# A change to a kernel

A Trainium2 kernel in raw Bass. Each change is traced through the code before it is run; then its result is given, and at the end why.

## The inputs

From the reference program:

~~~python
kernel_name = 'mk_cond_seq_d1_seqx_r4_7ba63e'
_drawn_inputs = setup_inputs
def setup_inputs(seed: int=0):
    np.random.seed(seed)
    _w = jnp.asarray
    def _rec_inputs():
        import jax
        import jax.numpy as jnp
        _rk = jax.random.key(seed)
        x = -0.0003482 + 1 * jax.random.normal(jax.random.fold_in(_rk, 1), (32, 256, 288), jnp.float32)
        _lenS = 256 - jax.random.randint(jax.random.fold_in(_rk, 7), (32,), 0, max(1, 256 // 4) + 1, jnp.int32)
        _lenS2 = 256 - jax.random.randint(jax.random.fold_in(_rk, 8), (32,), 0, max(1, 256 // 4) + 1, jnp.int32)
        cond_1152 = 0.00257642 + 1.0011 * jax.random.normal(jax.random.fold_in(_rk, 11), (32, 288), jnp.float32)
        return (x, cond_1152)
    x, cond_1152 = _rec_inputs()
    def _L0_cond_setup():
        import jax, jax.numpy as jnp
        import numpy as np
        from jax.scipy.linalg import expm
        N, D, COND_DIM = (288, 64, 288)
        B, T = (16, 256)
        def _rotation(cond, W, b):
            v = jax.nn.silu(cond) @ W.T + b
            iu, ju = jnp.triu_indices(D, k=1)
            A = jnp.zeros((cond.shape[0], D, D), dtype=v.dtype)
            A = A.at[:, iu, ju].set(v).at[:, ju, iu].set(-v)
            return expm(A)
        key = jax.random.key(seed)
        k1, k2, k3, k4, k5 = jax.random.split(key, 5)
        x = jax.random.normal(k1, (B, T, N), dtype=jnp.float32)
        cond = jax.random.normal(k2, (B, COND_DIM), dtype=jnp.float32)
        P = jax.random.normal(k3, (N, D), dtype=jnp.float32)
        n_skew = D * (D - 1) // 2
        bound = 1.0 / np.sqrt(COND_DIM)
        W = jax.random.uniform(k4, (n_skew, COND_DIM), minval=-bound, maxval=bound, dtype=jnp.float32)
        b = jax.random.uniform(k5, (n_skew,), minval=-bound, maxval=bound, dtype=jnp.float32)
        return {'x': x, 'cond': cond, 'P': P, 'W': W, 'b': b}
    _L0_cond_all = _L0_cond_setup()
    _L0_cond_in = {k: v for k, v in _L0_cond_all.items() if k in ('P', 'W', 'b')}
    del _L0_cond_all
    return {'x': x, 'cond_1152': cond_1152, 'L0_cond_P': _L0_cond_in['P'], 'L0_cond_W': _L0_cond_in['W'], 'L0_cond_b': _L0_cond_in['b']}
def setup_inputs(seed=0):
    import zlib
    import numpy as np
    out = dict(_drawn_inputs(seed))
    spreads = {}
    factors = {}
    for name, (base, spread) in spreads.items():
        noise = np.random.default_rng([zlib.crc32(name.encode()), seed]).standard_normal(out[name].shape)
        drawn = base * np.exp(spread * noise) if base else spread * noise
        out[name] = jnp.asarray(drawn.astype(out[name].dtype))
    for name, factor in factors.items():
        out[name] = (out[name] * factor).astype(out[name].dtype)
    return out
~~~

## The kernel

This version passes the check below. Parts that the changes do not touch are left out, as marked.

~~~python
from contextlib import ExitStack
import concourse.bass as bass
from concourse import mybir
F32 = mybir.dt.float32
F32R = mybir.dt.float32r
BF16 = mybir.dt.bfloat16
I32 = mybir.dt.int32
ALU = mybir.AluOpType
ACT = mybir.ActivationFunctionType
AX = mybir.AxisListType
NB = 32
T = 256
N = 288
D = 64
NC = 3
KC = N // NC
GB = 2
NG = NB // GB
BT = GB * T
NQ = NB // 2
PG = 4
NPG = NQ // PG
Q = 32
JH = Q // 2
IDLE_START, IDLE_G, IDLE_N0, IDLE_N, IDLE_S, IDLE_F = 20, 4, 3, 1, 1, 6
LEVELS = 3
EXTRA = 10
NORM_LIMIT = 21.0
NEWTON = 6
SWEEPS = 12
GENERAL_NEWTON = 24
NEWTON_TOL = 1e-4
SIGN_MARGIN = 256.0
C2, C3, C4, C5, C6 = 0.0416666571657677, 0.00138887393400706, 2.479333172713527e-05, 2.734932968796656e-07, 1.8413557053625046e-09
S1, S2, S3, S4, S5 = 0.166666591359001, 0.008333188068671657, 0.00019832099913381806, 2.7302947877662567e-06, 2.1809401449776777e-08
def rotation_kernel(nc, xb, cond, pc, pt, wd, bd, out):
    with ExitStack() as ctx:
        def sb(name, shape, dt=F32):
            return ctx.enter_context(nc.sbuf_tensor(name, shape, dt))
        def sem(name):
            return ctx.enter_context(nc.semaphore(name))
        x = sb("x", [KC, NG, NC, BT])
        def at_room(*tensors):
            with ExitStack() as room:
                return [room.enter_context(nc.sbuf_tensor(name, shape, dt)) for name, shape, dt in tensors]
        wq, xs = at_room(("wq", [KC + 1, NC, JH, 4 * Q], F32), ("xs", [KC, 2, NC, 2, BT], F32R))
        pair = [128, NQ, 2, D]
        bdz, bdz2, zz, r1, sc, zb = at_room(
            ("bdz", [128, NQ, 128], F32), ("bdz2", [128, NQ, 128], F32),
            ("zz", pair, F32), ("r1", pair, F32), ("sc", pair, F32), ("zb", pair, F32))
        zz_flat, r1_flat = (t[:, :, :, :].rearrange("p q k d -> p (q k d)") for t in (zz, r1))
        v1, v2, tri1, tri2 = (zz_flat[:, k:k + 512].rearrange("p (q j) -> p q j", q=NQ) for k in range(0, 2048, 512))
        tri3, tri4 = (r1_flat[:, k:k + 512].rearrange("p (q j) -> p q j", q=NQ) for k in range(0, 1024, 512))
        fh, em, tmp, fl, ys = at_room(
            ("fh", [128, NB, 2, D], F32R), ("em", [128, NQ, D], F32), ("tmp", [KC, 2, BT], F32),
            ("fl", [128, NB, 2, D], F32R), ("ys", [128, 2, 2, BT], F32R))
# ... lines 57 to 71 left out
        onesm = sb("onesm", [128, 128])
        upm = sb("upm", [128, Q])
        lom = sb("lom", [128, Q])
        ups = sb("ups", [128, Q])
        los = sb("los", [128, Q])
# ... lines 77 to 87 left out
        ul = sb("ul", [D, 2 * D])
# ... lines 89 to 102 left out
        vsq = sb("vsq", [128, JH, NB])
        vss = sb("vss", [128, NB])
        cnt = sb("cnt", [128, 1])
        nfac = sb("nfac", [128, 1])
        fac = sb("fac", [128, 1])
        more = sb("more", [1, 1], I32)
        bdb = sb("bdb", [128, NQ, 128])
        wst = sb("wst", [128, 2, BT], F32R)
        ps = [ctx.enter_context(nc.psum_tensor(f"ps{i}", [128, 512], F32)) for i in range(8)]
        pq = ps[0:2]
        py = ps[2:4]
        pe_ = ps[4:8]
        out_banks = (pe_[0], pe_[1], pq[0]), (pq[1], pe_[2], pe_[3])
        p_in, pt_in, c_in = sem("p_in"), sem("pt_in"), sem("c_in")
        w_in = [sem(f"w_in{i}") for i in range(4)]
        b_in = sem("b_in")
        x_in = [sem("x_in0"), sem("x_in1")]
# ... lines 120 to 124 left out
        dv = sem("dv")
        g_ps, gdiag, groot = sem("g_ps"), sem("gdiag"), sem("groot")
        qr_mm, qr_sb = sem("qr_mm"), sem("qr_sb")
        y_mm, y_sb = sem("y_mm"), sem("y_sb")
        v_mm, b_sb = sem("v_mm"), sem("b_sb")
        vsq_done, vss_sb, vss_mm, v1_sb, v2_sb = sem("vsq_done"), sem("vss_sb"), sem("vss_mm"), sem("v1_sb"), sem("v2_sb")
        fac_sb = sem("fac_sb")
        p_hi, p_lo, x_hi, x_lo_pool, x_lo_dve = sem("p_hi"), sem("p_lo"), sem("x_hi"), sem("x_lo_pool"), sem("x_lo_dve")
        bd0, bdz_clear = sem("bd0"), sem("bdz_clear")
        flags = sem("flags")
        st_mm, st_sb = sem("st_mm"), sem("st_sb")
        ex_mm = sem("ex_mm")
        ex_act, ex_dve, ex_pool = sem("ex_act"), sem("ex_dve"), sem("ex_pool")
# ... lines 138 to 142 left out
        y_hi, y_lo_dve, y_lo_pool = sem("y_hi"), sem("y_lo_dve"), sem("y_lo_pool")
        w_mm, w_hi, w_lo = sem("w_mm"), sem("w_hi"), sem("w_lo")
        o_mm, o_dve, o_act, o_pool = sem("o_mm"), sem("o_dve"), sem("o_act"), sem("o_pool")
# ... lines 146 to 148 left out
        def _(sp):
            sp.dma_start(pcs[:, :, :], pc).then_inc(p_in, 16)
            sp.dma_start(pts[:, :], pt).then_inc(pt_in, 16)
            sp.dma_start(cnd[:, :, :], cond).then_inc(c_in, 16)
            sp.dma_start(x[:, 0, :, :], xb[0, :, :, :]).then_inc(x_in[0], 16)
            sp.dma_start(x[:, 1, :, :], xb[1, :, :, :]).then_inc(x_in[1], 16)
            sp.dma_start(wq[KC:KC + 1, 0, :, :], bd).then_inc(b_in, 16)
            WQ = JH // 4
            for k in range(4):
                for r in range(2):
                    g = 2 + 2 * k + r
                    sp.wait_ge(x_in[r], 16 * (k + 1))
                    sp.dma_start(x[:, g, :, :], xb[g, :, :, :]).then_inc(x_in[r], 16)
                sp.dma_start(wq[0:KC, :, k * WQ:(k + 1) * WQ, :], wd[:, :, k * WQ:(k + 1) * WQ, :]).then_inc(w_in[k], 16)
            for k in range(4, NG // 2 - 1):
                for r in range(2):
                    g = 2 + 2 * k + r
                    sp.wait_ge(x_in[r], 16 * (k + 1))
                    sp.dma_start(x[:, g, :, :], xb[g, :, :, :]).then_inc(x_in[r], 16)
            for g in range(NG):
                sp.wait_ge(o_dve, 2 * g + 2)
                sp.wait_ge(o_pool, g + 1)
                sp.dma_start(out[g, :, :, :], x[:, g, :, :]).then_inc(stored, 16)
            sp.wait_ge(stored, 16 * NG)
        @block.gpsimd
        def _(pool):
            n = [0]
            def link(ins):
                n[0] += 1
                ins.then_inc(pool_chain, 1)
                pool.wait_ge(pool_chain, n[0])
# ... lines 180 to 203 left out
            link(nc.gpsimd.memset(colm[:, 0:D], 1.0))
            link(nc.gpsimd.memset(colm[:, D:2 * D], 0.0))
            link(nc.gpsimd.memset(onesm[:, :], 1.0))
            nc.gpsimd.memset(silu[KC:KC + 1, :, :], 1.0).then_inc(masks, 1)
            with pool.Fori(0, NG // 2) as h:
                for r in range(2):
                    pool.wait_ge(x_hi, h * 2 + (r + 1))
                    nc.gpsimd.tensor_tensor(xs[:, r, 0:2, 1, :], x[:, bass.ds(h * 2 + r, 1), 0:2, :].rearrange("p a c t -> p (a c) t"),
                                            xs[:, r, 0:2, 0, :].bitcast(F32), ALU.subtract).then_inc(x_lo_pool, 1)
            nc.gpsimd.memset(bdb[:, :, :], 0.0).then_inc(bdz_clear, 1)
            pool.wait_ge(v_mm, 1)
            nc.gpsimd.memset(bdz[:, :, :], 0.0)
            nc.gpsimd.memset(bdz2[:, :, :], 0.0).then_inc(bdz_clear, 1)
            with pool.Fori(0, LEVELS + 1) as lv:
                for g in range(NPG):
                    qs = slice(g * PG, (g + 1) * PG)
                    pool.wait_ge(ex_dve, lv * NPG + (3 * NPG + g + 1))
                    nc.gpsimd.tensor_tensor(bdb[0:D, qs, 0:D], sc[0:D, qs, 1, :],
                                            onesm[0:D, 0:D].rearrange("p (a d) -> p a d", a=1).to_broadcast([D, PG, D]),
                                            ALU.mult).then_inc(ex_pool, 1)
            for g in range(-1, NG):
                if g % 2 == 0 and g + 1 < NG:
                    pool.wait_ge(y_hi, g + 2)
                    nc.gpsimd.tensor_tensor(ys[:, 1, 1, :], y[:, g + 1, :], ys[:, 1, 0, :].bitcast(F32),
                                            ALU.subtract).then_inc(y_lo_pool, 1)
                if g >= 1:
                    k = g - 1
                    pool.wait_ge(o_act, k + 1)
                    nc.gpsimd.tensor_tensor(x[:, k, 2, :], x[:, k, 2, :], tmp[:, k % 2, :], ALU.add).then_inc(o_pool, 1)
            pool.wait_ge(o_act, NG)
            nc.gpsimd.tensor_tensor(x[:, NG - 1, 2, :], x[:, NG - 1, 2, :], tmp[:, (NG - 1) % 2, :], ALU.add).then_inc(o_pool, 1)
        def f_twice(k):
            return pe_[k][:, :].rearrange("p (b a d) -> p b a d", b=8, a=1).to_broadcast([128, 8, 2, D])
        @block.scalar
        def _(act):
            act.wait_ge(c_in, 16)
            nc.scalar.activation(cexp[:, :, :], cnd[:, :, :], ACT.Exp, scale=-1.0).then_inc(exp_done, 1)
            act.wait_ge(gdiag, 1)
            nc.scalar.activation(small[:, 1:2], small[:, 0:1], ACT.Sqrt).then_inc(groot, 1)
            act.wait_ge(p_in, 16)
            nc.scalar.activation(phl[:, :, 0, :], pcs[:, :, :], ACT.Copy).then_inc(p_hi, 1)
            for r in range(2):
                act.wait_ge(x_in[r], 16)
                nc.scalar.activation(xs[:, r, :, 0, :], x[:, r, :, :], ACT.Copy).then_inc(x_hi, 1)
            with act.Fori(0, NG // 2 - 1) as h:
                for r in range(2):
                    act.wait_ge(y_mm, h * 2 + (r + 1))
                    nc.scalar.activation(y[:, bass.ds(h * 2 + r, 1), :].rearrange("p a t -> p (a t)"),
                                         py[r][:, :], ACT.Copy).then_inc(y_sb, 1)
                    act.wait_ge(x_in[r], h * 16 + 32)
                    nc.scalar.activation(xs[:, r, :, 0, :], x[:, bass.ds(h * 2 + (2 + r), 1), :, :].rearrange("p a c t -> p (a c) t"),
                                         ACT.Copy).then_inc(x_hi, 1)
            for g in (NG - 2, NG - 1):
                act.wait_ge(y_mm, g + 1)
                nc.scalar.activation(y[:, g, :], py[g % 2][:, :], ACT.Copy).then_inc(y_sb, 1)
            act.wait_ge(v_mm, 1)
            nc.scalar.activation(vsq[:, :, :].rearrange("p j b -> p (j b)"), pe_[0][:, :], ACT.Square).then_inc(vsq_done, 1)
            act.wait_ge(fac_sb, 1)
            act.wait_ge(v1_sb, 4)
            for h in range(2):
                nc.scalar.activation(zb[h * D:h * D + Q, :, 1, Q:D], v1[h * D + Q:(h + 1) * D, :, :], ACT.Copy,
                                     scale=fac[h * D + Q:(h + 1) * D, 0:1]).then_inc(b_sb, 1)
            act.wait_ge(v2_sb, 1)
            for h in range(2):
                nc.scalar.activation(zb[h * D + Q:(h + 1) * D, :, 1, 0:Q], v2[h * D + Q:(h + 1) * D, :, :], ACT.Copy,
# ... lines 269 to 289 left out
            def y_high(g):
                if g >= 2:
                    act.wait_ge(w_mm, g - 1)
                nc.scalar.activation(ys[:, g % 2, 0, :], y[:, g, :], ACT.Copy).then_inc(y_hi, 1)
            act.wait_ge(em_sb, 1)
            y_high(0)
            def f_high(k):
                act.wait_ge(f_mm, k + 1)
                nc.scalar.activation(fh[:, k * 8:(k + 1) * 8, :, :], f_twice(k), ACT.Copy).then_inc(f_hi, 1)
            f_high(0)
            f_high(1)
            for g in range(NG + 1):
                if g + 1 < NG:
                    y_high(g + 1)
                if g < NG:
                    act.wait_ge(w_mm, g + 1)
                    if g >= 2:
                        act.wait_ge(o_mm, 3 * (g - 1))
                    nc.scalar.activation(wst[:, g % 2, :], py[g % 2][:, :], ACT.Copy).then_inc(w_hi, 1)
                if g in (1, 2):
                    f_high(g + 1)
                if g >= 1:
                    k = g - 1
                    act.wait_ge(o_mm, 3 * k + 3)
                    if k >= 2:
                        act.wait_ge(o_pool, k - 1)
# ... lines 316 to 344 left out
        def q1_pe(mmsem):
            nc.tensor.matmul(pq[1][0:D, 0:D], pts[:, 0:D], xx[:, 0:D], start=True, stop=True)
            nc.tensor.matmul(pq[1][0:D, D:2 * D], xx[:, 0:D], pts[:, 0:D], start=True, stop=True).then_inc(mmsem, 1)
        def q1_dve(v, mmsem, k, sbsem, dvsem, base):
            v.wait_ge(mmsem, k)
            nc.vector.tensor_copy(qq[:, :], pq[1][0:D, 0:2 * D]).then_inc(dvsem, 1)
            v.wait_ge(dvsem, base + 1)
            nc.vector.tensor_tensor_reduce(out=junk[:, 0:D], in0=qq[:, 0:D], in1=ident[0:D, 0:D], scale=0.5, scalar=-0.5,
                                           op0=ALU.mult, op1=ALU.add, accum_out=qh[:, 0:1]).then_inc(dvsem, 1)
            v.wait_ge(dvsem, base + 2)
            nc.vector.memset(ul[:, :], 0.0).then_inc(sbsem, 1)
        def sweep_pe(pe, mmsem, sbsem, k):
            pe.wait_ge(sbsem, k)
            nc.tensor.matmul(pq[0][:, D:2 * D], ul[:, :], ul[:, D:2 * D], start=True, stop=True)
            nc.tensor.matmul(pq[0][0:D, 0:D], ul[:, D:2 * D], ul[:, 0:D], start=True, stop=True).then_inc(mmsem, 1)
        def x_low(v, g, r):
            v.wait_ge(x_hi, g + 1)
            src = x[:, g, 2, :] if isinstance(g, int) else x[:, bass.ds(g, 1), 2, :].rearrange("p a t -> p (a t)")
            nc.vector.tensor_tensor(xs[:, r, 2, 1, :], src, xs[:, r, 2, 0, :].bitcast(F32), ALU.subtract).then_inc(x_lo_dve, 1)
        SWEEP_DV = 5
        def sweep_dve(v, mmsem, k, sbsem, dvsem, base, dst):
            v.wait_ge(mmsem, k)
            nc.vector.tensor_tensor_reduce(out=junk[:, 0:D], in0=pq[0][0:D, 0:D], in1=ident[0:D, 0:D],
                                           scale=-0.5, scalar=qh[:, 0:1], op0=ALU.mult, op1=ALU.add,
                                           accum_out=hp[:, 0:1]).then_inc(dvsem, 1)
            nc.vector.tensor_tensor(cc[:, :], qq[:, :], pq[0][0:D, 0:2 * D], ALU.subtract).then_inc(dvsem, 1)
            v.wait_ge(dvsem, base + 1)
            nc.vector.scalar_tensor_tensor(out=uh[:, :], in0=hp[:, :], scalar=-0.5, in1=hp[:, :],
                                           op0=ALU.is_ge, op1=ALU.add).then_inc(dvsem, 1)
            v.wait_ge(dvsem, base + 2)
            nc.vector.tensor_scalar(cl[:, :], cc[:, :], 4.0, -4.0, ALU.min, ALU.max).then_inc(dvsem, 1)
            v.wait_ge(dvsem, base + 3)
            nc.vector.reciprocal(ur[:, :], uh[:, :]).then_inc(dvsem, 1)
            v.wait_ge(dvsem, base + 4)
            nc.vector.tensor_tensor(dst[:, 0:D], cl[:, 0:D], su[:, :], ALU.mult)
            v.wait_ge(dvsem, base + 5)
            nc.vector.scalar_tensor_tensor(out=dst[:, D:2 * D], in0=cl[:, D:2 * D], scalar=ur[:, 0:1],
                                           in1=suh[:, :], op0=ALU.mult, op1=ALU.mult).then_inc(sbsem, 1)
        GEN_STEPS = D * GENERAL_NEWTON
        GEN_X = 3 * GEN_STEPS + 1
# ... lines 385 to 409 left out
        def _(v):
            count = [0]
            def out_(ins):
                ins.then_inc(dv, 1)
                count[0] += 1
                return count[0]
            def start_x():
                for h in range(2):
                    last = nc.vector.tensor_scalar(xx[:, h * D:(h + 1) * D], ident[0:D, 0:D], small[:, 2:3], None, ALU.mult)
                return last
# ... lines 420 to 446 left out
            k = 3 * NEWTON + 1
            q1_dve(v, qr_mm, k, qr_sb, dv, count[0])
            count[0] += 2
            base = count[0]
            with_x = (NG - NEWTON) // 2
            with v.Fori(0, with_x) as i:
                for r in range(2):
                    sweep_dve(v, qr_mm, i * 2 + (k + 1 + r), qr_sb, dv, i * (2 * SWEEP_DV) + (base + r * SWEEP_DV), ul)
                    x_low(v, i * 2 + (NEWTON + r), r)
            with v.Fori(2 * with_x, SWEEPS) as i:
                sweep_dve(v, qr_mm, i + (k + 1), qr_sb, dv, i * SWEEP_DV + base, ul)
            count[0] += SWEEPS * SWEEP_DV
            k += SWEEPS + 1
            sweep_dve(v, qr_mm, k, qr_sb, dv, count[0], ul2)
            count[0] += SWEEP_DV
            v.wait_ge(qr_sb, k + 1)
            v.wait_ge(dv, out_(nc.vector.tensor_tensor(junk[:, :], ul[:, :], ul2[:, :], ALU.subtract)))
            v.wait_ge(dv, out_(nc.vector.tensor_scalar(small[:, 4:5], hp[:, :], 2.0, 1.0, ALU.mult, ALU.add)))
            v.wait_ge(dv, out_(nc.vector.tensor_reduce(small[:, 5:6], junk[:, :], AX.X, ALU.max, apply_absolute_value=True)))
            v.wait_ge(dv, out_(nc.vector.tensor_scalar(stats[:, 1:2], small[:, 5:6], SIGN_MARGIN, None, ALU.mult)))
            nc.vector.tensor_reduce(stats[:, 2:3], small[:, 4:5], AX.X, ALU.max, apply_absolute_value=True, negate=True).then_inc(st_sb, 1)
            v.wait_ge(st_mm, 1)
# ... lines 469 to 490 left out
            v.wait_ge(uu_mm, 1)
            nc.vector.tensor_scalar(uuh[:, :], pq[1][:, 0:N], sg[:, 0:1], None, ALU.mult).then_inc(uu_sb, 1)
            v.wait_ge(uu_sb, 1)
            nc.vector.scalar_tensor_tensor(out=uul[:, :], in0=pq[1][:, 0:N], scalar=sg[:, 0:1], in1=uuh[:, :].bitcast(F32),
                                           op0=ALU.mult, op1=ALU.subtract).then_inc(uu_sb, 1)
            v.wait_ge(vsq_done, 1)
            nc.vector.tensor_reduce(vss[:, :], vsq[:, :, :].rearrange("p j b -> p b j"), AX.X, ALU.add).then_inc(vss_sb, 1)
            for jh in range(2):
                for h in range(2):
                    src = pe_[0][jh * D:(jh + 1) * D, :].rearrange("p (j b) -> p b j", j=JH)
                    nc.vector.tensor_copy(v1[h * D:(h + 1) * D, :, jh * JH:(jh + 1) * JH],
                                          src[:, h * NQ:(h + 1) * NQ, :]).then_inc(v1_sb, 1)
            v.wait_ge(v1_sb, 4)
            nc.vector.transpose(v2[:, :, :].rearrange("p q j -> p (q j)"), v1[:, :, :].rearrange("p q j -> p (q j)")).then_inc(v2_sb, 1)
            v.wait_ge(vss_mm, 1)
            v.wait_ge(dv, out_(nc.vector.tensor_reduce(cnt[:, :], pe_[1][:, 0:NB], AX.X, ALU.max)))
            nc.vector.tensor_scalar(more[0:1, 0:1], cnt[0:1, :], NORM_LIMIT ** 2, None, ALU.is_gt).then_inc(flags, 1)
            v.wait_ge(dv, out_(nc.vector.tensor_scalar(fac[:, :], cnt[:, :], NORM_LIMIT ** 2, (2.0 ** -EXTRA - 1.0) * 2.0 ** -LEVELS,
                                                       ALU.is_gt, ALU.mult)))
            v.wait_ge(dv, out_(nc.vector.tensor_scalar(fac[:, :], fac[:, :], 2.0 ** -LEVELS, None, ALU.add)))
            nc.vector.tensor_scalar(nfac[:, :], fac[:, :], -1.0, None, ALU.mult).then_inc(fac_sb, 1)
            nc.vector.tensor_scalar(ups[:, :], upm[:, :], fac[:, 0:1], None, ALU.mult)
            v.wait_ge(dv, out_(nc.vector.tensor_scalar(los[:, :], lom[:, :], fac[:, 0:1], None, ALU.mult)))
            v.wait_ge(v2_sb, 1)
            v.wait_ge(y_mm, NG)
            for dst, src, mask in ((tri1, v1, ups), (tri2, v2, los), (tri3, v2, ups), (tri4, v1, los)):
                last = out_(nc.vector.tensor_tensor(dst[:, :, :], src[:, :, :],
                                                    mask[:, :].rearrange("p (a j) -> p a j", a=1).to_broadcast([128, NQ, Q]), ALU.mult))
            v.wait_ge(dv, last)
            for h in range(2):
                rows, other = slice(h * D, h * D + Q), slice(h * D + Q, (h + 1) * D)
                nc.vector.tensor_tensor(zb[rows, :, 1, 0:Q], tri1[rows, :, :], tri2[rows, :, :], ALU.subtract).then_inc(b_sb, 1)
                nc.vector.tensor_tensor(zb[other, :, 1, Q:D], tri3[rows, :, :], tri4[rows, :, :], ALU.subtract).then_inc(b_sb, 1)
            v.wait_ge(b_sb, 8)
            v.wait_ge(bdz_clear, 1)
            for h in range(2):
                last = nc.vector.tensor_copy(bdb[h * D:(h + 1) * D, :, h * D:(h + 1) * D], zb[h * D:(h + 1) * D, :, 1, :])
            last.then_inc(bd0, 1)
            def diag_from_psum(dst, g, scale):
                qs = slice(g * PG, (g + 1) * PG)
                for h in range(2):
                    last = nc.vector.tensor_scalar(
                        dst[h * D:(h + 1) * D, qs, h * D:(h + 1) * D],
                        pe_[g][h * D:(h + 1) * D, 0:PG * D].rearrange("p (q d) -> p q d", q=PG), scale, None, ALU.mult)
                return last
# ... lines 536 to 573 left out
            with v.Fori(0, LEVELS) as lv:
                for g in range(NPG):
# ... lines 576 to 578 left out
                    nc.vector.scalar_tensor_tensor(out=sc[:, qs, 1, :], in0=sc[:, qs, 1, :], scalar=2.0, in1=pg[:, :, 0, :],
                                                   op0=ALU.mult, op1=ALU.add).then_inc(ex_dve, 1)
            v.wait_ge(ex_act, (3 + LEVELS) * NPG)
            v.wait_ge(ex_pool, (1 + LEVELS) * NPG)
            v.wait_ge(ex_dve, (4 + LEVELS) * NPG)
            deeper = v.value_load(more[0:1, 0:1], min_val=0, max_val=1)
            with v.If(deeper):
                with v.Fori(0, EXTRA) as lv:
                    for g in range(NPG):
# ... lines 588 to 599 left out
            nc.vector.scalar_tensor_tensor(out=em[:, :, :], in0=sc[:, :, 0, :], scalar=-0.5, in1=sc[:, :, 1, :],
                                           op0=ALU.mult, op1=ALU.add).then_inc(em_sb, 1)
            def f_low(k):
                v.wait_ge(f_hi, k + 1)
                nc.vector.tensor_tensor(fl[:, k * 8:(k + 1) * 8, :, :], f_twice(k), fh[:, k * 8:(k + 1) * 8, :, :].bitcast(F32),
                                        ALU.subtract).then_inc(f_lo, 1)
            for g in range(NG + 1):
                if g < NG and g % 2 == 0:
                    v.wait_ge(y_hi, g + 1)
                    nc.vector.tensor_tensor(ys[:, 0, 1, :], y[:, g, :], ys[:, 0, 0, :].bitcast(F32), ALU.subtract).then_inc(y_lo_dve, 1)
                if g == 0:
                    f_low(0)
                    f_low(1)
                if g < NG:
                    v.wait_ge(w_hi, g + 1)
                    nc.vector.tensor_tensor(wst[D:128, g % 2, :], py[g % 2][D:128, :], wst[D:128, g % 2, :].bitcast(F32),
                                            ALU.subtract).then_inc(w_lo, 1)
                if g in (1, 2):
                    f_low(g + 1)
                if g >= 1:
                    for c in range(2):
                        v.wait_ge(o_mm, 3 * (g - 1) + c + 1)
                        nc.vector.tensor_tensor(x[:, g - 1, c, :], out_banks[(g - 1) % 2][c][0:KC, :], x[:, g - 1, c, :], ALU.add).then_inc(o_dve, 1)
        @block.tensor
        def _(pe):
            def keep_clock(n, bank=pe_[3]):
                for _ in range(n):
                    nc.tensor.matmul(bank[:, :], idle[:, 0:128], idle[:, :], start=True, stop=True)
# ... lines 628 to 631 left out
                last = nc.tensor.matmul(pq[0][0:D, 0:D], pcs[:, c, :], pcs[:, c, :], start=(c == 0), stop=(c == NC - 1))
            last.then_inc(g_ps, 1)
            def y_part(g, r, c, k):
                if k == 0 and c == 0:
                    pe.wait_ge(x_lo_pool, g + 1)
                    if not isinstance(g, int) or g >= 2:
                        pe.wait_ge(y_sb, g - 1)
                if k == 0 and c == 2:
                    pe.wait_ge(x_lo_dve, g + 1)
                ins = nc.tensor.matmul(py[r][:, :], phl[:, c, :, :].rearrange("p k d -> p (k d)"), xs[:, r, c, k, :],
                                       start=(c == 0 and k == 0), stop=(c == NC - 1 and k == 1))
                if c == NC - 1 and k == 1:
                    ins.then_inc(y_mm, 1)
            def y_chunk(g, r, c):
                for k in range(2):
                    y_part(g, r, c, k)
            def block_fill(g, r):
                it = iter(range(NC))
                def fill():
                    y_chunk(g, r, next(it))
                    keep_clock(IDLE_N)
                return fill
            def v_column(j):
                if j % (JH // 4) == 0:
                    pe.wait_ge(w_in[j // (JH // 4)], 16)
                for c in range(NC):
                    kc = KC + 1 if c == 0 else KC
                    last = nc.tensor.matmul(pe_[0][:, j * NB:(j + 1) * NB], wq[0:kc, c, j, :],
                                            silu[0:kc, c, :], start=(c == 0), stop=(c == NC - 1))
                if j == JH - 1:
                    last.then_inc(v_mm, 1)
# ... lines 663 to 678 left out
            for j in range(SWEEPS):
                sweep_pe(pe, qr_mm, qr_sb, k + 1 + j)
                if j + NEWTON - 1 < NG:
                    for c in range(NC):
                        y_chunk(j + NEWTON - 1, (j + NEWTON - 1) % 2, c)
                for _ in range(JH * (j + 1) // SWEEPS - JH * j // SWEEPS):
                    v_column(next(columns))
                keep_clock(IDLE_S)
            k += SWEEPS + 1
            sweep_pe(pe, qr_mm, qr_sb, k)
            pe.wait_ge(st_sb, 1)
# ... lines 690 to 696 left out
            pe.wait_ge(final, 1)
            nc.tensor.matmul(pq[1][:, 0:N], xd[:, :, :].rearrange("p k d -> p (k d)"), pts[:, :],
                             start=True, stop=True).then_inc(uu_mm, 1)
            pe.wait_ge(vss_sb, 1)
            nc.tensor.matmul(pe_[1][:, 0:NB], onesm[:, :], vss[:, :], start=True, stop=True).then_inc(vss_mm, 1)
            def products(g, left, right, done, idle_after=0):
                if idle_after:
                    keep_clock(idle_after)
                for q in range(PG):
                    p = g * PG + q
                    last = nc.tensor.matmul(pe_[g][:, q * 2 * D:(q + 1) * 2 * D], left[:, p, :],
                                            right[:, p, :, :].rearrange("p k d -> p (k d)"), start=True, stop=True)
                last.then_inc(done, 1)
# ... lines 710 to 722 left out
            with pe.Fori(0, LEVELS) as lv:
                for g in range(NPG):
                    pe.wait_ge(ex_act, lv * NPG + (2 * NPG + g + 1))
                    pe.wait_ge(ex_pool, lv * NPG + (g + 1))
                    products(g, bdb, sc, ex_mm)
            pe.wait_ge(ex_pool, NPG * (1 + LEVELS))
            pe.wait_ge(ex_act, (3 + LEVELS) * NPG)
            pe.wait_ge(flags, 2)
            deeper = pe.value_load(more[0:1, 0:1], min_val=0, max_val=1)
            with pe.If(deeper):
                for g in range(NPG):
# ... lines 734 to 781 left out
def kernel(x, cond_1152, L0_cond_P, L0_cond_W, L0_cond_b):
# ... lines 783 to 787 left out
    P = np.asarray(L0_cond_P)
# ... lines 789 to 796 left out
    W = np.asarray(L0_cond_W)
# ... lines 798 to 801 left out
    args = [nc.dram_tensor(k, a.shape, mybir.dt.from_np(a.dtype), kind="ExternalInput").ap() for k, a in arrays.items()]
    out = nc.dram_tensor("out", xb.shape, F32, kind="ExternalOutput").ap()
# ... lines 804 to 808 left out
~~~

## The check

Each version is built for the chip and then run in the instruction-level simulator with its race detector on. The run must end, and the outputs must be finite and agree with the reference within bounds. A version can fail by a data race, a semaphore race, a deadlock, NaN or inf, wrong values, a read of memory that it has not written, or a refusal by the build. The simulator fills memory that was never written with NaN and refuses most reads of bytes that still belong to an earlier tile.

## Change 1, to the kernel above

~~~diff
--- before.py
+++ after.py
@@ -22,11 +22,12 @@
 NPG = NQ // PG
 Q = 32
 JH = Q // 2
-IDLE_START, IDLE_G, IDLE_N0, IDLE_N, IDLE_S, IDLE_F = 20, 4, 3, 1, 1, 6
+IDLE_START, IDLE_G, IDLE_N0, IDLE_N, IDLE_S, IDLE_S2, IDLE_F = 6, 4, 3, 1, 0, 2, 3
 LEVELS = 3
 EXTRA = 10
 NORM_LIMIT = 21.0
 NEWTON = 6
+V_SWEEPS = 8
 SWEEPS = 12
 GENERAL_NEWTON = 24
 NEWTON_TOL = 1e-4
@@ -45,12 +46,11 @@
                 return [room.enter_context(nc.sbuf_tensor(name, shape, dt)) for name, shape, dt in tensors]
         wq, xs = at_room(("wq", [KC + 1, NC, JH, 4 * Q], F32), ("xs", [KC, 2, NC, 2, BT], F32R))
         pair = [128, NQ, 2, D]
-        bdz, bdz2, zz, r1, sc, zb = at_room(
-            ("bdz", [128, NQ, 128], F32), ("bdz2", [128, NQ, 128], F32),
-            ("zz", pair, F32), ("r1", pair, F32), ("sc", pair, F32), ("zb", pair, F32))
-        zz_flat, r1_flat = (t[:, :, :, :].rearrange("p q k d -> p (q k d)") for t in (zz, r1))
-        v1, v2, tri1, tri2 = (zz_flat[:, k:k + 512].rearrange("p (q j) -> p q j", q=NQ) for k in range(0, 2048, 512))
-        tri3, tri4 = (r1_flat[:, k:k + 512].rearrange("p (q j) -> p q j", q=NQ) for k in range(0, 1024, 512))
+        bdz, zb, zz, r1, sc, bdz2 = at_room(
+            ("bdz", [128, NQ, 128], F32), ("zb", pair, F32), ("zz", pair, F32),
+            ("r1", pair, F32), ("sc", pair, F32), ("bdz2", [128, NQ, 128], F32))
+        flat = zz[:, :, :, :].rearrange("p q k d -> p (q k d)")
+        v1, v2, tri1, tri2 = (flat[:, k:k + 512].rearrange("p (q j) -> p q j", q=NQ) for k in range(0, 2048, 512))
         fh, em, tmp, fl, ys = at_room(
             ("fh", [128, NB, 2, D], F32R), ("em", [128, NQ, D], F32), ("tmp", [KC, 2, BT], F32),
             ("fl", [128, NB, 2, D], F32R), ("ys", [128, 2, 2, BT], F32R))
@@ -107,12 +107,14 @@
         fac = sb("fac", [128, 1])
         more = sb("more", [1, 1], I32)
         bdb = sb("bdb", [128, NQ, 128])
+        (vtri,) = at_room(("vtri", [128, 1024], F32))
+        tri3, tri4 = (vtri[:, k * 512:(k + 1) * 512].rearrange("p (q j) -> p q j", q=NQ) for k in range(2))
         wst = sb("wst", [128, 2, BT], F32R)
         ps = [ctx.enter_context(nc.psum_tensor(f"ps{i}", [128, 512], F32)) for i in range(8)]
         pq = ps[0:2]
         py = ps[2:4]
         pe_ = ps[4:8]
-        out_banks = (pe_[0], pe_[1], pq[0]), (pq[1], pe_[2], pe_[3])
+        out_banks = (pe_[0], pq[0], pq[1]), (pe_[1], pe_[2], pe_[3])
         p_in, pt_in, c_in = sem("p_in"), sem("pt_in"), sem("c_in")
         w_in = [sem(f"w_in{i}") for i in range(4)]
         b_in = sem("b_in")
@@ -125,13 +127,13 @@
         dv = sem("dv")
         g_ps, gdiag, groot = sem("g_ps"), sem("gdiag"), sem("groot")
         qr_mm, qr_sb = sem("qr_mm"), sem("qr_sb")
-        y_mm, y_sb = sem("y_mm"), sem("y_sb")
+        xs_used, y_sb = sem("xs_used"), sem("y_sb")
         v_mm, b_sb = sem("v_mm"), sem("b_sb")
         vsq_done, vss_sb, vss_mm, v1_sb, v2_sb = sem("vsq_done"), sem("vss_sb"), sem("vss_mm"), sem("v1_sb"), sem("v2_sb")
         fac_sb = sem("fac_sb")
         p_hi, p_lo, x_hi, x_lo_pool, x_lo_dve = sem("p_hi"), sem("p_lo"), sem("x_hi"), sem("x_lo_pool"), sem("x_lo_dve")
         bd0, bdz_clear = sem("bd0"), sem("bdz_clear")
-        flags = sem("flags")
+        flags, more_sb = sem("flags"), sem("more_sb")
         st_mm, st_sb = sem("st_mm"), sem("st_sb")
         ex_mm = sem("ex_mm")
         ex_act, ex_dve, ex_pool = sem("ex_act"), sem("ex_dve"), sem("ex_pool")
@@ -204,15 +206,17 @@
             link(nc.gpsimd.memset(colm[:, 0:D], 1.0))
             link(nc.gpsimd.memset(colm[:, D:2 * D], 0.0))
             link(nc.gpsimd.memset(onesm[:, :], 1.0))
+            link(nc.gpsimd.memset(bdb[:, :, :], 0.0))
             nc.gpsimd.memset(silu[KC:KC + 1, :, :], 1.0).then_inc(masks, 1)
             with pool.Fori(0, NG // 2) as h:
                 for r in range(2):
-                    pool.wait_ge(x_hi, h * 2 + (r + 1))
-                    nc.gpsimd.tensor_tensor(xs[:, r, 0:2, 1, :], x[:, bass.ds(h * 2 + r, 1), 0:2, :].rearrange("p a c t -> p (a c) t"),
-                                            xs[:, r, 0:2, 0, :].bitcast(F32), ALU.subtract).then_inc(x_lo_pool, 1)
-            nc.gpsimd.memset(bdb[:, :, :], 0.0).then_inc(bdz_clear, 1)
+                    for c in range(2):
+                        pool.wait_ge(x_hi, h * 6 + (3 * r + c + 1))
+                        nc.gpsimd.tensor_tensor(xs[:, r, c, 1, :], x[:, bass.ds(h * 2 + r, 1), c, :].rearrange("p a t -> p (a t)"),
+                                                xs[:, r, c, 0, :].bitcast(F32), ALU.subtract).then_inc(x_lo_pool, 1)
             pool.wait_ge(v_mm, 1)
-            nc.gpsimd.memset(bdz[:, :, :], 0.0)
+            nc.gpsimd.memset(bdz[:, :, :], 0.0).then_inc(bdz_clear, 1)
+            pool.wait_ge(xs_used, 3 * NG)
             nc.gpsimd.memset(bdz2[:, :, :], 0.0).then_inc(bdz_clear, 1)
             with pool.Fori(0, LEVELS + 1) as lv:
                 for g in range(NPG):
@@ -221,17 +225,15 @@
                     nc.gpsimd.tensor_tensor(bdb[0:D, qs, 0:D], sc[0:D, qs, 1, :],
                                             onesm[0:D, 0:D].rearrange("p (a d) -> p a d", a=1).to_broadcast([D, PG, D]),
                                             ALU.mult).then_inc(ex_pool, 1)
-            for g in range(-1, NG):
-                if g % 2 == 0 and g + 1 < NG:
-                    pool.wait_ge(y_hi, g + 2)
-                    nc.gpsimd.tensor_tensor(ys[:, 1, 1, :], y[:, g + 1, :], ys[:, 1, 0, :].bitcast(F32),
-                                            ALU.subtract).then_inc(y_lo_pool, 1)
-                if g >= 1:
-                    k = g - 1
-                    pool.wait_ge(o_act, k + 1)
-                    nc.gpsimd.tensor_tensor(x[:, k, 2, :], x[:, k, 2, :], tmp[:, k % 2, :], ALU.add).then_inc(o_pool, 1)
-            pool.wait_ge(o_act, NG)
-            nc.gpsimd.tensor_tensor(x[:, NG - 1, 2, :], x[:, NG - 1, 2, :], tmp[:, (NG - 1) % 2, :], ALU.add).then_inc(o_pool, 1)
+            def y_low_odd(g):
+                pool.wait_ge(y_hi, g + 1)
+                nc.gpsimd.tensor_tensor(ys[:, 1, 1, :], y[:, g, :], ys[:, 1, 0, :].bitcast(F32), ALU.subtract).then_inc(y_lo_pool, 1)
+            y_low_odd(1)
+            for k in range(NG):
+                if k % 2 == 0 and k + 3 < NG:
+                    y_low_odd(k + 3)
+                pool.wait_ge(o_act, k + 1)
+                nc.gpsimd.tensor_tensor(x[:, k, 2, :], x[:, k, 2, :], tmp[:, k % 2, :], ALU.add).then_inc(o_pool, 1)
         def f_twice(k):
             return pe_[k][:, :].rearrange("p (b a d) -> p b a d", b=8, a=1).to_broadcast([128, 8, 2, D])
         @block.scalar
@@ -244,20 +246,22 @@
             nc.scalar.activation(phl[:, :, 0, :], pcs[:, :, :], ACT.Copy).then_inc(p_hi, 1)
             for r in range(2):
                 act.wait_ge(x_in[r], 16)
-                nc.scalar.activation(xs[:, r, :, 0, :], x[:, r, :, :], ACT.Copy).then_inc(x_hi, 1)
+                for c in range(NC):
+                    nc.scalar.activation(xs[:, r, c, 0, :], x[:, r, c, :], ACT.Copy).then_inc(x_hi, 1)
             with act.Fori(0, NG // 2 - 1) as h:
                 for r in range(2):
-                    act.wait_ge(y_mm, h * 2 + (r + 1))
+                    act.wait_ge(x_in[r], h * 16 + 32)
+                    for c in range(NC):
+                        act.wait_ge(xs_used, h * 6 + (3 * r + c + 1))
+                        nc.scalar.activation(xs[:, r, c, 0, :], x[:, bass.ds(h * 2 + (2 + r), 1), c, :].rearrange("p a t -> p (a t)"),
+                                             ACT.Copy).then_inc(x_hi, 1)
                     nc.scalar.activation(y[:, bass.ds(h * 2 + r, 1), :].rearrange("p a t -> p (a t)"),
                                          py[r][:, :], ACT.Copy).then_inc(y_sb, 1)
-                    act.wait_ge(x_in[r], h * 16 + 32)
-                    nc.scalar.activation(xs[:, r, :, 0, :], x[:, bass.ds(h * 2 + (2 + r), 1), :, :].rearrange("p a c t -> p (a c) t"),
-                                         ACT.Copy).then_inc(x_hi, 1)
+            act.wait_ge(v1_sb, 4)
+            nc.scalar.activation(vsq[:, :, :].rearrange("p j b -> p (j b)"), pe_[0][:, :], ACT.Square).then_inc(vsq_done, 1)
             for g in (NG - 2, NG - 1):
-                act.wait_ge(y_mm, g + 1)
+                act.wait_ge(xs_used, 3 * g + 3)
                 nc.scalar.activation(y[:, g, :], py[g % 2][:, :], ACT.Copy).then_inc(y_sb, 1)
-            act.wait_ge(v_mm, 1)
-            nc.scalar.activation(vsq[:, :, :].rearrange("p j b -> p (j b)"), pe_[0][:, :], ACT.Square).then_inc(vsq_done, 1)
             act.wait_ge(fac_sb, 1)
             act.wait_ge(v1_sb, 4)
             for h in range(2):
@@ -296,18 +300,21 @@
             def f_high(k):
                 act.wait_ge(f_mm, k + 1)
                 nc.scalar.activation(fh[:, k * 8:(k + 1) * 8, :, :], f_twice(k), ACT.Copy).then_inc(f_hi, 1)
+            y_high(1)
             f_high(0)
-            f_high(1)
             for g in range(NG + 1):
-                if g + 1 < NG:
-                    y_high(g + 1)
                 if g < NG:
                     act.wait_ge(w_mm, g + 1)
                     if g >= 2:
                         act.wait_ge(o_mm, 3 * (g - 1))
                     nc.scalar.activation(wst[:, g % 2, :], py[g % 2][:, :], ACT.Copy).then_inc(w_hi, 1)
-                if g in (1, 2):
-                    f_high(g + 1)
+                if g + 2 < NG:
+                    y_high(g + 2)
+                if g == 0:
+                    f_high(1)
+                if g == 1:
+                    f_high(2)
+                    f_high(3)
                 if g >= 1:
                     k = g - 1
                     act.wait_ge(o_mm, 3 * k + 3)
@@ -358,7 +365,7 @@
             nc.tensor.matmul(pq[0][:, D:2 * D], ul[:, :], ul[:, D:2 * D], start=True, stop=True)
             nc.tensor.matmul(pq[0][0:D, 0:D], ul[:, D:2 * D], ul[:, 0:D], start=True, stop=True).then_inc(mmsem, 1)
         def x_low(v, g, r):
-            v.wait_ge(x_hi, g + 1)
+            v.wait_ge(x_hi, g * 3 + 3)
             src = x[:, g, 2, :] if isinstance(g, int) else x[:, bass.ds(g, 1), 2, :].rearrange("p a t -> p (a t)")
             nc.vector.tensor_tensor(xs[:, r, 2, 1, :], src, xs[:, r, 2, 0, :].bitcast(F32), ALU.subtract).then_inc(x_lo_dve, 1)
         SWEEP_DV = 5
@@ -447,18 +454,61 @@
             k = 3 * NEWTON + 1
             q1_dve(v, qr_mm, k, qr_sb, dv, count[0])
             count[0] += 2
+            def v_out(jh):
+                for h in range(2):
+                    src = pe_[0][jh * D:(jh + 1) * D, :].rearrange("p (j b) -> p b j", j=JH)
+                    nc.vector.tensor_copy(v1[h * D:(h + 1) * D, :, jh * JH:(jh + 1) * JH],
+                                          src[:, h * NQ:(h + 1) * NQ, :]).then_inc(v1_sb, 1)
+            def v_first():
+                v.wait_ge(vsq_done, 1)
+                nc.vector.tensor_reduce(vss[:, :], vsq[:, :, :].rearrange("p j b -> p b j"), AX.X, ALU.add).then_inc(vss_sb, 1)
+            def v_second():
+                v.wait_ge(v_mm, 1)
+                v_out(0)
+                v_out(1)
+            def v_transposed():
+                v.wait_ge(v1_sb, 4)
+                nc.vector.transpose(v2[:, :, :].rearrange("p q j -> p (q j)"), v1[:, :, :].rearrange("p q j -> p (q j)")).then_inc(v2_sb, 1)
+            def v_scale():
+                v.wait_ge(vss_mm, 1)
+                v.wait_ge(dv, out_(nc.vector.tensor_reduce(cnt[:, :], pe_[1][:, 0:NB], AX.X, ALU.max)))
+                nc.vector.tensor_scalar(more[0:1, 0:1], cnt[0:1, :], NORM_LIMIT ** 2, None, ALU.is_gt).then_inc(more_sb, 1)
+                v.wait_ge(dv, out_(nc.vector.tensor_scalar(fac[:, :], cnt[:, :], NORM_LIMIT ** 2, (2.0 ** -EXTRA - 1.0) * 2.0 ** -LEVELS,
+                                                           ALU.is_gt, ALU.mult)))
+                v.wait_ge(dv, out_(nc.vector.tensor_scalar(fac[:, :], fac[:, :], 2.0 ** -LEVELS, None, ALU.add)))
+                nc.vector.tensor_scalar(nfac[:, :], fac[:, :], -1.0, None, ALU.mult).then_inc(fac_sb, 1)
+                nc.vector.tensor_scalar(ups[:, :], upm[:, :], fac[:, 0:1], None, ALU.mult)
+                out_(nc.vector.tensor_scalar(los[:, :], lom[:, :], fac[:, 0:1], None, ALU.mult))
+            behind = [v_second, v_first, v_transposed, v_scale]
             base = count[0]
-            with_x = (NG - NEWTON) // 2
-            with v.Fori(0, with_x) as i:
+            with v.Fori(0, V_SWEEPS // 2) as i:
                 for r in range(2):
                     sweep_dve(v, qr_mm, i * 2 + (k + 1 + r), qr_sb, dv, i * (2 * SWEEP_DV) + (base + r * SWEEP_DV), ul)
                     x_low(v, i * 2 + (NEWTON + r), r)
-            with v.Fori(2 * with_x, SWEEPS) as i:
-                sweep_dve(v, qr_mm, i + (k + 1), qr_sb, dv, i * SWEEP_DV + base, ul)
-            count[0] += SWEEPS * SWEEP_DV
+            count[0] += V_SWEEPS * SWEEP_DV
+            for i in range(V_SWEEPS, SWEEPS):
+                sweep_dve(v, qr_mm, k + 1 + i, qr_sb, dv, count[0], ul)
+                count[0] += SWEEP_DV
+                if NEWTON + i < NG:
+                    x_low(v, NEWTON + i, i % 2)
+                behind[i - V_SWEEPS]()
             k += SWEEPS + 1
             sweep_dve(v, qr_mm, k, qr_sb, dv, count[0], ul2)
             count[0] += SWEEP_DV
+            v.wait_ge(dv, count[0])
+            v.wait_ge(v2_sb, 1)
+            for dst, src, mask in ((tri1, v1, ups), (tri2, v2, los), (tri3, v2, ups), (tri4, v1, los)):
+                last = out_(nc.vector.tensor_tensor(dst, src,
+                                                    mask[:, :].rearrange("p (a j) -> p a j", a=1).to_broadcast([128, NQ, Q]), ALU.mult))
+            v.wait_ge(dv, last)
+            for h in range(2):
+                rows, other = slice(h * D, h * D + Q), slice(h * D + Q, (h + 1) * D)
+                nc.vector.tensor_tensor(zb[rows, :, 1, 0:Q], tri1[rows, :, :], tri2[rows, :, :], ALU.subtract).then_inc(b_sb, 1)
+                nc.vector.tensor_tensor(zb[other, :, 1, Q:D], tri3[rows, :, :], tri4[rows, :, :], ALU.subtract).then_inc(b_sb, 1)
+            v.wait_ge(b_sb, 8)
+            for h in range(2):
+                last = nc.vector.tensor_copy(bdb[h * D:(h + 1) * D, :, h * D:(h + 1) * D], zb[h * D:(h + 1) * D, :, 1, :])
+            last.then_inc(bd0, 1)
             v.wait_ge(qr_sb, k + 1)
             v.wait_ge(dv, out_(nc.vector.tensor_tensor(junk[:, :], ul[:, :], ul2[:, :], ALU.subtract)))
             v.wait_ge(dv, out_(nc.vector.tensor_scalar(small[:, 4:5], hp[:, :], 2.0, 1.0, ALU.mult, ALU.add)))
@@ -493,39 +543,6 @@
             v.wait_ge(uu_sb, 1)
             nc.vector.scalar_tensor_tensor(out=uul[:, :], in0=pq[1][:, 0:N], scalar=sg[:, 0:1], in1=uuh[:, :].bitcast(F32),
                                            op0=ALU.mult, op1=ALU.subtract).then_inc(uu_sb, 1)
-            v.wait_ge(vsq_done, 1)
-            nc.vector.tensor_reduce(vss[:, :], vsq[:, :, :].rearrange("p j b -> p b j"), AX.X, ALU.add).then_inc(vss_sb, 1)
-            for jh in range(2):
-                for h in range(2):
-                    src = pe_[0][jh * D:(jh + 1) * D, :].rearrange("p (j b) -> p b j", j=JH)
-                    nc.vector.tensor_copy(v1[h * D:(h + 1) * D, :, jh * JH:(jh + 1) * JH],
-                                          src[:, h * NQ:(h + 1) * NQ, :]).then_inc(v1_sb, 1)
-            v.wait_ge(v1_sb, 4)
-            nc.vector.transpose(v2[:, :, :].rearrange("p q j -> p (q j)"), v1[:, :, :].rearrange("p q j -> p (q j)")).then_inc(v2_sb, 1)
-            v.wait_ge(vss_mm, 1)
-            v.wait_ge(dv, out_(nc.vector.tensor_reduce(cnt[:, :], pe_[1][:, 0:NB], AX.X, ALU.max)))
-            nc.vector.tensor_scalar(more[0:1, 0:1], cnt[0:1, :], NORM_LIMIT ** 2, None, ALU.is_gt).then_inc(flags, 1)
-            v.wait_ge(dv, out_(nc.vector.tensor_scalar(fac[:, :], cnt[:, :], NORM_LIMIT ** 2, (2.0 ** -EXTRA - 1.0) * 2.0 ** -LEVELS,
-                                                       ALU.is_gt, ALU.mult)))
-            v.wait_ge(dv, out_(nc.vector.tensor_scalar(fac[:, :], fac[:, :], 2.0 ** -LEVELS, None, ALU.add)))
-            nc.vector.tensor_scalar(nfac[:, :], fac[:, :], -1.0, None, ALU.mult).then_inc(fac_sb, 1)
-            nc.vector.tensor_scalar(ups[:, :], upm[:, :], fac[:, 0:1], None, ALU.mult)
-            v.wait_ge(dv, out_(nc.vector.tensor_scalar(los[:, :], lom[:, :], fac[:, 0:1], None, ALU.mult)))
-            v.wait_ge(v2_sb, 1)
-            v.wait_ge(y_mm, NG)
-            for dst, src, mask in ((tri1, v1, ups), (tri2, v2, los), (tri3, v2, ups), (tri4, v1, los)):
-                last = out_(nc.vector.tensor_tensor(dst[:, :, :], src[:, :, :],
-                                                    mask[:, :].rearrange("p (a j) -> p a j", a=1).to_broadcast([128, NQ, Q]), ALU.mult))
-            v.wait_ge(dv, last)
-            for h in range(2):
-                rows, other = slice(h * D, h * D + Q), slice(h * D + Q, (h + 1) * D)
-                nc.vector.tensor_tensor(zb[rows, :, 1, 0:Q], tri1[rows, :, :], tri2[rows, :, :], ALU.subtract).then_inc(b_sb, 1)
-                nc.vector.tensor_tensor(zb[other, :, 1, Q:D], tri3[rows, :, :], tri4[rows, :, :], ALU.subtract).then_inc(b_sb, 1)
-            v.wait_ge(b_sb, 8)
-            v.wait_ge(bdz_clear, 1)
-            for h in range(2):
-                last = nc.vector.tensor_copy(bdb[h * D:(h + 1) * D, :, h * D:(h + 1) * D], zb[h * D:(h + 1) * D, :, 1, :])
-            last.then_inc(bd0, 1)
             def diag_from_psum(dst, g, scale):
                 qs = slice(g * PG, (g + 1) * PG)
                 for h in range(2):
@@ -581,6 +598,7 @@
             v.wait_ge(ex_act, (3 + LEVELS) * NPG)
             v.wait_ge(ex_pool, (1 + LEVELS) * NPG)
             v.wait_ge(ex_dve, (4 + LEVELS) * NPG)
+            v.wait_ge(more_sb, 1)
             deeper = v.value_load(more[0:1, 0:1], min_val=0, max_val=1)
             with v.If(deeper):
                 with v.Fori(0, EXTRA) as lv:
@@ -603,23 +621,28 @@
                 v.wait_ge(f_hi, k + 1)
                 nc.vector.tensor_tensor(fl[:, k * 8:(k + 1) * 8, :, :], f_twice(k), fh[:, k * 8:(k + 1) * 8, :, :].bitcast(F32),
                                         ALU.subtract).then_inc(f_lo, 1)
+            def y_low(g):
+                v.wait_ge(y_hi, g + 1)
+                nc.vector.tensor_tensor(ys[:, 0, 1, :], y[:, g, :], ys[:, 0, 0, :].bitcast(F32), ALU.subtract).then_inc(y_lo_dve, 1)
+            y_low(0)
+            f_low(0)
             for g in range(NG + 1):
-                if g < NG and g % 2 == 0:
-                    v.wait_ge(y_hi, g + 1)
-                    nc.vector.tensor_tensor(ys[:, 0, 1, :], y[:, g, :], ys[:, 0, 0, :].bitcast(F32), ALU.subtract).then_inc(y_lo_dve, 1)
-                if g == 0:
-                    f_low(0)
-                    f_low(1)
                 if g < NG:
                     v.wait_ge(w_hi, g + 1)
                     nc.vector.tensor_tensor(wst[D:128, g % 2, :], py[g % 2][D:128, :], wst[D:128, g % 2, :].bitcast(F32),
                                             ALU.subtract).then_inc(w_lo, 1)
-                if g in (1, 2):
-                    f_low(g + 1)
+                if g == 0:
+                    f_low(1)
                 if g >= 1:
                     for c in range(2):
                         v.wait_ge(o_mm, 3 * (g - 1) + c + 1)
-                        nc.vector.tensor_tensor(x[:, g - 1, c, :], out_banks[(g - 1) % 2][c][0:KC, :], x[:, g - 1, c, :], ALU.add).then_inc(o_dve, 1)
+                        nc.vector.tensor_tensor(x[:, g - 1, c, :], out_banks[(g - 1) % 2][c][0:KC, :], x[:, g - 1, c, :],
+                                                ALU.add).then_inc(o_dve, 1)
+                if g == 1:
+                    f_low(2)
+                    f_low(3)
+                if g % 2 == 0 and g + 2 < NG:
+                    y_low(g + 2)
         @block.tensor
         def _(pe):
             def keep_clock(n, bank=pe_[3]):
@@ -632,16 +655,16 @@
                 last = nc.tensor.matmul(pq[0][0:D, 0:D], pcs[:, c, :], pcs[:, c, :], start=(c == 0), stop=(c == NC - 1))
             last.then_inc(g_ps, 1)
             def y_part(g, r, c, k):
-                if k == 0 and c == 0:
-                    pe.wait_ge(x_lo_pool, g + 1)
-                    if not isinstance(g, int) or g >= 2:
-                        pe.wait_ge(y_sb, g - 1)
+                if k == 0 and c == 0 and g >= 2:
+                    pe.wait_ge(y_sb, g - 1)
+                if k == 0 and c < 2:
+                    pe.wait_ge(x_lo_pool, 2 * g + c + 1)
                 if k == 0 and c == 2:
                     pe.wait_ge(x_lo_dve, g + 1)
                 ins = nc.tensor.matmul(py[r][:, :], phl[:, c, :, :].rearrange("p k d -> p (k d)"), xs[:, r, c, k, :],
                                        start=(c == 0 and k == 0), stop=(c == NC - 1 and k == 1))
-                if c == NC - 1 and k == 1:
-                    ins.then_inc(y_mm, 1)
+                if k == 1:
+                    ins.then_inc(xs_used, 1)
             def y_chunk(g, r, c):
                 for k in range(2):
                     y_part(g, r, c, k)
@@ -681,9 +704,13 @@
                 if j + NEWTON - 1 < NG:
                     for c in range(NC):
                         y_chunk(j + NEWTON - 1, (j + NEWTON - 1) % 2, c)
-                for _ in range(JH * (j + 1) // SWEEPS - JH * j // SWEEPS):
-                    v_column(next(columns))
-                keep_clock(IDLE_S)
+                if j < V_SWEEPS:
+                    for _ in range(JH * (j + 1) // V_SWEEPS - JH * j // V_SWEEPS):
+                        v_column(next(columns))
+                if j == V_SWEEPS + 2:
+                    pe.wait_ge(vss_sb, 1)
+                    nc.tensor.matmul(pe_[1][:, 0:NB], onesm[:, :], vss[:, :], start=True, stop=True).then_inc(vss_mm, 1)
+                keep_clock(IDLE_S if j < V_SWEEPS else IDLE_S2)
             k += SWEEPS + 1
             sweep_pe(pe, qr_mm, qr_sb, k)
             pe.wait_ge(st_sb, 1)
@@ -697,8 +724,6 @@
             pe.wait_ge(final, 1)
             nc.tensor.matmul(pq[1][:, 0:N], xd[:, :, :].rearrange("p k d -> p (k d)"), pts[:, :],
                              start=True, stop=True).then_inc(uu_mm, 1)
-            pe.wait_ge(vss_sb, 1)
-            nc.tensor.matmul(pe_[1][:, 0:NB], onesm[:, :], vss[:, :], start=True, stop=True).then_inc(vss_mm, 1)
             def products(g, left, right, done, idle_after=0):
                 if idle_after:
                     keep_clock(idle_after)
@@ -727,7 +752,7 @@
                     products(g, bdb, sc, ex_mm)
             pe.wait_ge(ex_pool, NPG * (1 + LEVELS))
             pe.wait_ge(ex_act, (3 + LEVELS) * NPG)
-            pe.wait_ge(flags, 2)
+            pe.wait_ge(more_sb, 1)
             deeper = pe.value_load(more[0:1, 0:1], min_val=0, max_val=1)
             with pe.If(deeper):
                 for g in range(NPG):
~~~

### Trace

1. The diff in order:
 - idle counts change; `V_SWEEPS = 8` is added.
 - The middle room is reordered: `bdz, zb, zz, r1, sc, bdz2`.
 - `tri3`/`tri4` move to `vtri`, placed where `wst` follows.
 - `out_banks` is permuted.
 - `y_mm` becomes `xs_used`, and `more_sb` is new.
 - Pool: the `bdb` memset moves early, x lows go per chunk, `bdz2` waits on `xs_used`, the tail is reordered.
 - Scalar: x highs go per chunk, the y copy follows them, `vsq` waits on `v1_sb`, and `y_high`/`f_high` are reordered.
 - Vector: the v work moves into sweeps 8 to 11, the bdb build moves before the sign check, and the tail is reordered.
 - Tensor: `y_part` waits and increments, two columns per sweep, the vss matmul at j=10, and a `more_sb` wait.

2. Room bytes per partition. `wq` is 3·16·128·4 = 24576, at 0 to 24K; `xs` is 2·3·2·512·4 = 24576, at 24K to 48K. Each new middle tensor is 8192: bdz 0, zb 8K, zz 16K, r1 24K, sc 32K, bdz2 40K. Could early v work overwrite live `xs`? v1, v2, tri1, tri2 are in zz and the B writes in zb, all inside `wq`. `v_second` begins with `v.wait_ge(v_mm, 1)`, and v_mm is on the last wq matmul. tri3/tri4 no longer use r1. bdz2 lies over xs and has `pool.wait_ge(xs_used, 3 * NG)` = 48, the last x matmul. r1 and sc keep their offsets.

3. The third room: fh 0 to 16K, em 16K to 20K, tmp 20K to 24K, fl 24K to 40K, ys 40K to 48K. ys now covers bdz2 instead of zb, and fh covers zb instead of bdz2. `y_high(0)` follows `act.wait_ge(em_sb, 1)`, and em follows ex_act, ex_pool and ex_dve at their full counts, hence after the products. The extra-level lines are partly left out, but their results feed em too.

4. vtri is 4096 bytes; wst is 2·512·4 = 4096 at the same address. wst is first written after w_mm, far behind b_sb and bd0, which follow the tri3/tri4 reads. No overlap in time.

5. x handshake. Scalar gives x_hi three per group, 48 in all. Pool at h=0: x_hi 1, 2, then 4, 5; at h=7, r=1: 42+3+c+1 = 46, 47. Group 15's increments are 46 to 48, so these match. x_lo_pool is two per group, and the tensor wait `2 * g + c + 1` gives 31, 32 for g=15. `x_low` waits 3g+3 = 48.

6. Reuse of xs. Scalar writing group 2h+2+r, chunk c, waits h·6+3r+c+1. For group 15 (h=6, r=1, c=2) that is 42, the end of group 13, which used the same r. The increment sits on k=1, after k=0; the Trainium skill (TensorE: Matmul & The Clock Gate) says matmuls complete in program order. Pool and Vector lows follow x_hi, so they inherit this.

7. y copy. Its y_mm wait is gone; does the bank read come too soon? The c=2 wait just before is 3g+3 for that same y group, so it is complete. Group g needs y_sb g-1: group 15 needs 14, and the loop copies y 0 to 13, giving 14.

8. Can sweeps 8 to 11 cycle? Tensor j=8 runs group 13; columns ended at j=7 (2·8 = 16). Vector i=8: x_low(14) needs x_hi 45, given after group 12; then v_second gives v1_sb 4. Scalar passes v1_sb and gives vsq_done. Vector i=9 finishes its sweep and x_low(15) (x_hi 48 after group 13) before v_first. Tensor j=10 needs sweep 9, x_lo_dve 16, y_sb 14 and vss_sb; all are issued without needing j=10. Vector i=11 then finds vss_mm. Scalar then copies y 14 and 15 (xs_used 45, 48) and meets fac_sb. No cycle.

9. dv counts. Each sweep adds five (hp, cc, uh, cl, ur). v_scale adds four through out_, before the final sweep takes count[0] as base, so the final waits count from the right number. The los wait is dropped, but `v.wait_ge(dv, count[0])` stands before the tri products; ups precedes los on the same engine.

10. `b_sb, 8`: four from Vector, four from Scalar, whose inputs are fac, nfac, v1, v2. Scalar needs nothing from the later sign check, so Vector's earlier block ends.

11. bdb lost its bdz_clear wait. The memset is inside `link`, so it has completed before Pool emits x_lo_pool; Tensor waits on that before y matmuls and v_mm, and Vector waits on v_mm. Ordered. bdz_clear now reaches 2 only after both bdz and bdz2 are clear; any hidden wait for 2 keeps its meaning.

12. PSUM around v: Vector reads pe_[0], then Scalar, which waits v1_sb 4, so they do not collide. The vss matmul uses pe_[1], idle matmuls pe_[3]. v_scale reads pe_[1] after vss_mm.

13. more: the write increments more_sb and both printed loads wait for 1. flags now has one increment fewer. Scalar lines 269 to 289 are left out; a flags wait of 2 there cannot be confirmed or excluded.

14. Tail. y_high(g+2) waits w_mm g+1; g=0: y_high(2) after w_mm 1. Vector y_low(2) waits y_hi 3, issued in Scalar's step 0. Pool: k=0 does y_low_odd(3), y_hi 4 from Scalar step 1 before o_act 1; k=12 does group 15. Scalar k=4 needs o_pool 3, and Pool k=2 needs y_hi 6 and o_act 3, both from Scalar step 3. No cycle on the printed lines.

15. Output banks. Group 0 uses pe_[0], pq[0], pq[1]; group 1 uses pe_[1], pe_[2], pe_[3]. Could a write reach a bank before f_low reads it? The old map needed f_lo 2 by group 0 (its c=1 was pe_[1]), and 3 and 4 at group 1's c=1 and c=2. The new needs are 1 at group 0, then 2, 3, 4, so old-safe waits suffice. Vector issues f_low(1) in step 0 and f_low(2), f_low(3) in step 1, before consuming group 1. Group 2 reuses the banks of group 0 with the same c and readers.

16. f_low(1) now stands behind w_hi 1. A tensor wait for f_lo 2 before the first w product would hang; those lines (734 to 781) are left out. fh block 0 holds batches 0 to 7, groups 0 to 3, so the first w product has no data need for block 1.

17. Weighing: no printed fault appears. The riskiest new access is v1/zb written in the first room while x work still runs; `v.wait_ge(v_mm, 1)` and the reorder close it. What remains is hidden: f_lo placement and flags use. The forecast is a pass.

Verdict before the run: it passes the check (chance of passing: 77 in 100).

### Result

The version passed the check.

## Why change 1 passed

A near version failed with a data race:

~~~text
PsumBankConflict: PSUM bank conflict (core 0): Activation READ(ps4) and the earlier DVE READ(ps4) both use PSUM bank 4, partitions 0-31, and nothing orders them: the earlier instruction is DVE instruction #124 and engine Activation is only synchronized with DVE instructions through #113.
Prior Instruction I-862 : DVE TensorCopy out=[dt.float32@zz_set+131072:[[2048, 64], [32, 16], [1, 16]]] in=[dt.float32@ps4_set+16:[[512, 64], [1, 16], [32, 16]]]  update:S[v1_sb]++1
Current Instruction I-445 : ACT Activation wait:S[v_mm]>=1 out=[dt.float32@vsq_set:[[512, 128], [1, 512]]] in=[dt.float32@ps4_set:[[512, 128], [1, 512]], 0, 1, 0] func=ActivationFunctionType.Square  update:S[vsq_done]++1
~~~

From that version to this one:

~~~diff
--- before.py
+++ after.py
@@ -258,5 +258,5 @@
                     nc.scalar.activation(y[:, bass.ds(h * 2 + r, 1), :].rearrange("p a t -> p (a t)"),
                                          py[r][:, :], ACT.Copy).then_inc(y_sb, 1)
-            act.wait_ge(v_mm, 1)
+            act.wait_ge(v1_sb, 4)
             nc.scalar.activation(vsq[:, :, :].rearrange("p j b -> p (j b)"), pe_[0][:, :], ACT.Square).then_inc(vsq_done, 1)
             for g in (NG - 2, NG - 1):
~~~

The most fragile place is bank ps4, `pe_[0]`, which two engines read once the v matmuls are done. Vector copies it out in `v_out`, and Scalar squares it into `vsq`.

Before the change, Scalar waited `v_mm` and read first. Vector stood behind `v.wait_ge(vsq_done, 1)`, so `vsq_done` ordered the pair. The change reverses the order with `behind = [v_second, v_first, v_transposed, v_scale]`. `v_second` waits only `v_mm`, so `vsq_done` no longer protects the copies.

The near version kept `act.wait_ge(v_mm, 1)`, and one increment then released both readers. Its message names that pair: the DVE TensorCopy I-862 from `ps4_set` that updates `v1_sb`, and the Activation Square I-445 that waits `S[v_mm]>=1`. Scalar was synchronized with DVE only through #113, while the copy is #124.

This version has `act.wait_ge(v1_sb, 4)`. Each of the four copies increments `v1_sb` once, at completion, so 4 means that all of them have finished. Vector waits `vsq_done` only after issuing the copies, so no cycle forms.

The rule is the Trainium skill's (PSUM — Partial Sum Buffer): two engines may not access one bank and quadrant at once, reads against reads included. The message applies the same rule.

The trace in hindsight. The forecast was right. Step 12 decided it, with "Scalar, which waits v1_sb 4, so they do not collide", and step 8 showed that this wait closes no cycle. Step 17 ranked the early v1/zb writes as the riskiest access, while the near run shows that the ps4 read pair was one wait away from failing. Step 13 left a hidden `flags` wait open, and step 16 left open a tensor wait for f_lo 2 before the first w product. Both rested on left-out lines. The pass settles that neither hangs in the simulator; a chip run is not run.

To carry over. When a change swaps the order in which Vector and Scalar read one PSUM bank, check that the engine now second waits for the last read of the engine now first. A shared wait on the matmul that filled the bank does not order the two reads.
